# A change to a kernel

A Trainium2 kernel in Tile for eight cores. Each change is traced through the code before it is run; then its result is given, and at the end why.

## The inputs

From the reference program:

~~~python
kernel_name = 'mk_xattn_ffn_d1_seqx_r8_9f8753'
~~~

The reference program's inputs, by name, type and shape, before any split over the cores:

~~~text
x: bfloat16 [8, 256, 128]
ctx_512: bfloat16 [8, 1601, 64]
L0_xattn_Wq: bfloat16 [128, 128]
L0_xattn_bq: bfloat16 [128]
L0_xattn_Wk: bfloat16 [64, 128]
L0_xattn_bk: bfloat16 [128]
L0_xattn_Wv: bfloat16 [64, 128]
L0_xattn_bv: bfloat16 [128]
L0_ffn_norm_weight: bfloat16 [128]
L0_ffn_router_w: bfloat16 [8, 128]
L0_ffn_sw1: bfloat16 [128, 512]
L0_ffn_sb1: bfloat16 [512]
L0_ffn_sw2: bfloat16 [512, 128]
L0_ffn_sb2: bfloat16 [128]
L0_ffn_ew1: bfloat16 [8, 128, 512]
L0_ffn_eb1: bfloat16 [8, 512]
L0_ffn_ew2: bfloat16 [8, 512, 128]
L0_ffn_eb2: bfloat16 [8, 128]
~~~

## The kernel

This version passes the check below.

~~~python
import concourse.bass as bass
from concourse import mybir
from concourse.libnrt import (
    PhysicalAddress,
    get_dma_mask_from_physical,
    logical_to_physical_core_id,
)
BF = mybir.dt.bfloat16
F32 = mybir.dt.float32
ALU = mybir.AluOpType
ACT = mybir.ActivationFunctionType
X = mybir.AxisListType.X
LK = 1601
NT = 13
LAST = LK - 12 * 128
def input_shard_spec():
    ax = ("core_a", "core_b", "hbm")
    return {"x": (ax, None, None), "ctx_512": (ax, None, None)}
def kernel(tc, ins, outs):
    nc = tc.nc
    pe, act, dve, pool_e, sp = nc.tensor, nc.scalar, nc.vector, nc.gpsimd, nc.sync
    ins = {k: v[tuple(slice(None) for _ in v.shape)] for k, v in ins.items()}
    out = outs[0][:, :, :]
    x, ctx = ins["x"], ins["ctx_512"]
    ET = mybir.EngineType
    def row(name):
        return ins[name].rearrange("(o f) -> o f", o=1)
    with (
        nc.allow_non_contiguous_dma(reason="small vectors"),
        tc.sbuf_pool(name="sb", bufs=1) as sb,
        tc.sbuf_pool(name="rot", bufs=4) as rot,
        tc.psum_pool(name="psA", bufs=4) as psA,
        tc.psum_pool(name="psB", bufs=3) as psB,
        tc.psum_pool(name="psC", bufs=1) as psC,
        tc.manual_schedule(engines={ET.PE, ET.Activation, ET.DVE, ET.Pool}),
    ):
        x_sb = sb.tile([128, 2, 128], BF, name="x_sb")
        ctx_sb = sb.tile([128, NT + 1, 64], BF, name="ctx_sb")
        wq = sb.tile([128, 128], BF, name="wq")
        wk = sb.tile([128, 128], BF, name="wk")
        bq = sb.tile([128, 1], BF, name="bq")
        wvb = sb.tile([65, 129], BF, name="wvb")
        vec = sb.tile([128, 128], BF, name="vec")
        cb2 = sb.tile([128, 128], BF, name="cb2")
        b1r = sb.tile([128, 512], BF, name="b1r")
        w1s = [sb.tile([128, n, 512], BF, name=f"w1_{k}") for k, n in enumerate((1, 2, 2, 2, 2))]
        w2s = [sb.tile([128, n, 4, 128], BF, name=f"w2_{k}") for k, n in enumerate((1, 2, 2, 2, 2))]
        def load_experts(g):
            if g == 0:
                sp.dma_start(out=w1s[0][:, 0, :], in_=ins["L0_ffn_sw1"])
                sp.dma_start(
                    out=w2s[0][:, 0, :, :], in_=ins["L0_ffn_sw2"].rearrange("(p b) o -> p b o", b=4)
                )
            else:
                es = slice(2 * g - 2, 2 * g)
                sp.dma_start(out=w1s[g][:], in_=ins["L0_ffn_ew1"][es].rearrange("e d h -> d e h"))
                sp.dma_start(
                    out=w2s[g][:], in_=ins["L0_ffn_ew2"][es].rearrange("e (p b) o -> p e b o", b=4)
                )
        warm = sb.tile([128, 512], BF, name="warm")
        dve.memset(warm[:], 0.0)
        dve.memset(wk[64:128, :], 0.0)
        dve.memset(vec[:], 0.0)
        dve.memset(cb2[:], 0.0)
        act.preload_act_table_set("natural_log_exp_and_others")
        sp.dma_start(out=x_sb[:], in_=x[0].rearrange("(p i) d -> p i d", i=2))
        pool_e.dma_start(out=wq[:], in_=ins["L0_xattn_Wq"])
        pool_e.memset(ctx_sb[0:LAST, 13, :], 0.0)
        sp.dma_start(out=wk[0:64, :], in_=ins["L0_xattn_Wk"])
        sp.dma_start(
            out=ctx_sb[:, 0:12, :], in_=ctx[0, 0:1536, :].rearrange("(p j) d -> p j d", j=12)
        )
        pool_e.memset(b1r[:], 0.0)
        sp.dma_start(out=bq[:], in_=ins["L0_xattn_bq"].rearrange("(p f) -> p f", f=1))
        sp.dma_start(out=ctx_sb[0:LAST, 12, :], in_=ctx[0, 1536:LK, :])
        sp.dma_start(out=wvb[0:64, 0:128], in_=ins["L0_xattn_Wv"])
        sp.dma_start(out=wvb[64:65, 0:128], in_=row("L0_xattn_bv"))
        sp.dma_start(out=vec[0:8, :], in_=ins["L0_ffn_router_w"])
        sp.dma_start(out=vec[8:9, :], in_=row("L0_ffn_norm_weight"))
        sp.dma_start(out=b1r[0:8, :], in_=ins["L0_ffn_eb1"])
        sp.dma_start(out=b1r[8:9, :], in_=row("L0_ffn_sb1"))
        load_experts(1)
        load_experts(2)
        sp.dma_start(out=cb2[0:8, :], in_=ins["L0_ffn_eb2"])
        sp.dma_start(out=cb2[8:9, :], in_=row("L0_ffn_sb2"))
        load_experts(3)
        load_experts(4)
        load_experts(0)
        ident = sb.tile([128, 128], BF, name="ident")
        identf = sb.tile([128, 128], F32, name="identf")
        ctxT = sb.tile([65, NT * 128], BF, name="ctxT")
        ctx65 = sb.tile([128, NT, 65], BF, name="ctx65")
        cbarT = sb.tile([65, 2, 128], F32, name="cbarT")
        wvf = sb.tile([65, 129], F32, name="wvf")
        eps = sb.tile([128, 1], F32, name="eps")
        eps2 = sb.tile([128, 1], F32, name="eps2")
        every = sb.tile([128, 8, 256], BF, name="every")
        comb = sb.tile([128, 2, 128], F32, name="comb")
        corr = sb.tile([128, 128], F32, name="corr")
        r8 = sb.tile([128, 2, 8], F32, name="r8")
        pool_e.memset(ident[:], 0.0)
        pool_e.affine_select(
            out=ident[:], in_=ident[:], compare_op=ALU.not_equal, fill=1.0, base=0,
            pattern=[[-1, 128]], channel_multiplier=1,
        )
        act.activation(ctxT[64:65, :], warm[64:65, 0:1].to_broadcast([1, NT * 128]), ACT.Exp)
        dve.memset(eps[:], 1e-5)
        dve.memset(eps2[:], 1e-13)
        dve.memset(wvb[0:64, 128:129], 0.0)
        dve.memset(wvb[64:65, 128:129], 1.0)
        pool_e.memset(ctx65[:, :, 64:65], 1.0)
        pool_e.tensor_copy(ctx65[:, 0:4, 0:64], ctx_sb[:, 0:4, :])
        pool_e.tensor_copy(ctx65[:, 4:8, 0:64], ctx_sb[:, 4:8, :])
        pool_e.tensor_copy(ctx65[:, 8:12, 0:64], ctx_sb[:, 8:12, :])
        pool_e.tensor_copy(ctx65[0:LAST, 12, 0:64], ctx_sb[0:LAST, 12, :])
        pool_e.tensor_copy(wvf[:], wvb[:])
        pool_e.tensor_copy(identf[:], ident[:])
        pool_e.memset(comb[:], 0.0)
        pool_e.memset(comb[:, :, 8:9], 1.0)
        pool_e.memset(corr[:], 0.0)
        pool_e.memset(every[:], 0.0)
        pool_e.memset(r8[:], -1.0)
        def warm_up(*widths):
            wp = psC.tile([128, 512], F32, name="wp", tag="c")
            for w in widths:
                pe.matmul(wp[:, 0:w], lhsT=warm[:, 0:128], rhs=warm[:, 0:w], start=True, stop=True)
        warm_up(512, 512, 512, 512, 512, 128)
        st = sb.tile([128, 2, 6], F32, name="st")
        mv = sb.tile([128, 2, 2], F32, name="mv")
        rstd = sb.tile([128, 2], F32, name="rstd")
        xn = sb.tile([128, 2, 128], BF, name="xn")
        xnT = sb.tile([128, 256], BF, name="xnT")
        qs = sb.tile([128, 256], BF, name="qs")
        m_sb = sb.tile([128, 128], BF, name="m_sb")
        bqk = sb.tile([128, 1], F32, name="bqk")
        wqkT = sb.tile([128, 256], BF, name="wqkT")
        def ctx_t(a, b, tp=None, o=0):
            tp = tp or psA.tile([128, 1024], BF, name="tp", tag="a")
            for j in range(a, b):
                n = LAST if j == 12 else 128
                pe.transpose(
                    tp[:, (o + j - a) * 128 : (o + j - a) * 128 + n],
                    ctx_sb[0:n, j : j + 2, :].rearrange("p j d -> p (j d)"), ident[0:n, 0:n],
                )
            return tp
        def ctx_copy(tp, a, b):
            w = min(LK, b * 128) - a * 128
            dve.tensor_copy(ctxT[0:64, a * 128 : a * 128 + w], tp[0:64, 0:w])
        def ln1(i):
            dve.bn_stats(out=st[:, i, :], in_=x_sb[:, i, :])
            dve.bn_aggr(out=mv[:, i, :], in_=st[:, i, :])
            act.activation(rstd[:, i : i + 1], mv[:, i, 1:2], ACT.Ln, bias=eps[:])
            act.activation(rstd[:, i : i + 1], rstd[:, i : i + 1], ACT.Exp, scale=-0.5)
        def ln1_apply(i):
            dve.tensor_scalar(
                xn[:, i, :], x_sb[:, i, :], mv[:, i, 0:1], rstd[:, i : i + 1],
                op0=ALU.subtract, op1=ALU.mult,
            )
        def query_t(i):
            xp = psC.tile([128, 128], BF, name="xp", tag="c")
            pe.transpose(xp[:], xn[:, i, :], ident[:])
            return xp
        def query_copy(i, xp):
            dve.tensor_copy(xnT[:, i * 128 : (i + 1) * 128], xp[:])
        def query(i):
            qp = psC.tile([128, 128], F32, name="qp", tag="c")
            pe.matmul(
                qp[:], lhsT=m_sb[:], rhs=xnT[:, i * 128 : (i + 1) * 128], start=True, stop=True
            )
            return qp
        ln1(0)
        wp1 = psB.tile([128, 256], BF, name="wp1", tag="b")
        pe.transpose(wp1[:, 0:128], wq[:], ident[:])
        pe.transpose(wp1[:, 128:256], wk[:], ident[:])
        act.copy(wqkT[:], wp1[:])
        ln1(1)
        ln1_apply(0)
        warm_up(256)
        tp0 = ctx_t(0, 2)
        xp = query_t(0)
        mp = psB.tile([128, 129], F32, name="mp", tag="b")
        pe.matmul(mp[:, 0:128], lhsT=wqkT[:, 0:128], rhs=wqkT[:, 128:256], start=True, stop=True)
        pe.matmul(mp[:, 128:129], lhsT=wqkT[:, 128:256], rhs=bq[:], start=True, stop=True)
        ctx_t(2, 4, tp0, 2)
        query_copy(0, xp)
        act.copy(m_sb[:], mp[:, 0:128])
        act.copy(bqk[:], mp[:, 128:129])
        ln1_apply(1)
        ctx_copy(tp0, 0, 4)
        tp1 = ctx_t(4, 6)
        qp = query(0)
        act.activation(qs[:, 0:128], qp[:], ACT.Identity, bias=bqk[:])
        ctx_t(6, 8, tp1, 2)
        ctx_copy(tp1, 4, 8)
        pT = sb.tile([128, 2, NT, 128], BF, name="pT")
        groups = ((0, 4), (4, 8), (8, 12), (12, 13))
        def exps(i, g):
            a, b = groups[g]
            n0 = LAST if a == 12 else 128
            sp_ = psB.tile([128, 512], F32, name="sp_", tag="b")
            for j in range(a, b):
                n = LAST if j == 12 else 128
                pe.matmul(
                    sp_[0:n, (j - a) * 128 : (j - a + 1) * 128],
                    lhsT=ctxT[:, j * 128 : j * 128 + n], rhs=qs[0:65, i * 128 : (i + 1) * 128],
                    start=True, stop=True,
                )
            act.activation(
                pT[0:n0, i, a:b, :],
                sp_[0:n0, 0 : 128 * (b - a)].rearrange("p (j q) -> p j q", q=128), ACT.Exp,
            )
        cbs, ovs = {}, {}
        def pv(i, g):
            a, b = groups[g]
            if g == 0:
                cbs[i] = psA.tile([65, 128], F32, name="cb", tag="a")
            for j in range(a, b):
                n = LAST if j == 12 else 128
                pe.matmul(
                    cbs[i][:], lhsT=ctx65[0:n, j, :], rhs=pT[0:n, i, j, :],
                    start=(j == 0), stop=(j == 12),
                )
        def attn(i):
            dve.tensor_copy(cbarT[:, i, :], cbs[i][:])
            ovs[i] = psA.tile([128, 129], F32, name="ov", tag="a")
            pe.matmul(ovs[i][:], lhsT=cbarT[:, i, :], rhs=wvf[:], start=True, stop=True)
        x2 = sb.tile([128, 2, 128], F32, name="x2")
        rs = sb.tile([128, 2], F32, name="rs")
        xn2 = sb.tile([128, 2, 128], F32, name="xn2")
        st2 = sb.tile([128, 2, 6], F32, name="st2")
        mv2 = sb.tile([128, 2, 2], F32, name="mv2")
        rstd2 = sb.tile([128, 2], F32, name="rstd2")
        vT = sb.tile([128, 9], F32, name="vT")
        hT = sb.tile([128, 256], BF, name="hT")
        hTf = sb.tile([128, 256], F32, name="hTf")
        def residual(i):
            dve.reciprocal(rs[:, i : i + 1], ovs[i][:, 128:129])
            residual2(i)
        def residual2(i):
            dve.scalar_tensor_tensor(
                x2[:, i, :], ovs[i][:, 0:128], rs[:, i : i + 1], x_sb[:, i, :],
                op0=ALU.mult, op1=ALU.add,
            )
        def stats2(i):
            dve.bn_stats(out=st2[:, i, :], in_=x2[:, i, :])
            dve.bn_aggr(out=mv2[:, i, :], in_=st2[:, i, :])
        def norm_act(i):
            act.activation(
                rstd2[:, i : i + 1], mv2[:, i, 1:2], ACT.Ln, bias=eps2[:], scale=1.0 + 1e-8
            )
            act.activation(rstd2[:, i : i + 1], rstd2[:, i : i + 1], ACT.Exp, scale=-0.5)
        def norm_dve(i):
            dve.tensor_scalar(
                xn2[:, i, :], x2[:, i, :], mv2[:, i, 0:1], rstd2[:, i : i + 1],
                op0=ALU.subtract, op1=ALU.mult,
            )
        def normed(i):
            qsl = slice(i * 128, (i + 1) * 128)
            hp = psB.tile([128, 128], F32, name="hp", tag="b")
            pe.transpose(hp[:], xn2[:, i, :], identf[:])
            act.activation(hT[:, qsl], hp[:], ACT.Copy, scale=vT[:, 8:9])
            yield
            act.activation(hTf[:, qsl], hp[:], ACT.Copy, scale=vT[:, 8:9])
            yield
        pr = sb.tile([128, 2, 8], F32, name="pr")
        t8 = sb.tile([128, 2, 8], F32, name="t8")
        pm = sb.tile([128, 2, 8], F32, name="pm")
        den = sb.tile([128, 2], F32, name="den")
        cT = sb.tile([128, 256], BF, name="cT")
        def router(i):
            lg = psC.tile([128, 8], F32, name="lg", tag="c")
            pe.matmul(
                lg[:], lhsT=hTf[:, i * 128 : (i + 1) * 128], rhs=vT[:, 0:8], start=True, stop=True
            )
            yield
            act.activation(pr[:, i, :], lg[:], ACT.Exp, scale=-1.0)
            yield
            dve.tensor_scalar(pr[:, i, :], pr[:, i, :], 1.0, None, op0=ALU.add)
            yield
            dve.reciprocal(pr[:, i, :], pr[:, i, :])
            yield
            dve.max(out=t8[:, i, :], in_=pr[:, i, :])
            yield
            dve.tensor_copy(r8[:, i, 0:2], t8[:, i, 0:2])
            dve.scalar_tensor_tensor(
                den[:, i : i + 1], t8[:, i, 0:1], 1e-6, t8[:, i, 1:2], op0=ALU.add, op1=ALU.add
            )
            yield
            dve.match_replace(
                out=pm[:, i, :], in_to_replace=r8[:, i, :], in_values=pr[:, i, :], imm_value=-2.0
            )
            dve.reciprocal(den[:, i : i + 1], den[:, i : i + 1])
            yield
            dve.scalar_tensor_tensor(
                comb[:, i, 0:8], pm[:, i, :], 0.0, pr[:, i, :], op0=ALU.is_lt, op1=ALU.mult
            )
            yield
            dve.tensor_scalar(
                comb[:, i, 0:8], comb[:, i, 0:8], den[:, i : i + 1], None, op0=ALU.mult
            )
            yield
        def comb_t(i):
            cp = psC.tile([128, 128], F32, name="cp", tag="c")
            pe.transpose(cp[:], comb[:, i, :], identf[:])
            act.copy(cT[:, i * 128 : (i + 1) * 128], cp[:])
        b1f = sb.tile([128, 4, 9], F32, name="b1f")
        b1h = sb.tile([128, 4, 9], BF, name="b1h")
        nb1 = sb.tile([128, 4, 9], F32, name="nb1")
        acc = sb.tile([128, 2, 128], F32, name="acc")
        mine = sb.tile([128, 2, 128], BF, name="mine")
        def weights(e):
            k, s = (0, 0) if e == 8 else (e // 2 + 1, e % 2)
            return w1s[k][:, s, :].rearrange("d (p b) -> d b p", b=4), w2s[k][:, s, :, :]
        def pair_weights(e):
            w1e, w2e = w1s[e // 2 + 1], w2s[e // 2 + 1]
            return w1e[:].rearrange("d s (p b) -> d s b p", b=4), w2e[:]
        def act_blocks(e):
            return 1 if e in (0, 1) else 3 if e in (4, 5, 8) else 2
        class Pair:
            def __init__(self, e):
                self.e = e
                self.hps, self.hs, self.eo = {}, {}, None
            def up(self, i):
                w1e, _ = pair_weights(self.e)
                self.hps[i] = [
                    psA.tile([128, 2, 2, 128], F32, name="hps", tag="a") for _ in range(2)
                ]
                for s in range(2):
                    for b in range(4):
                        pe.matmul(
                            self.hps[i][b // 2][:, s, b % 2, :], lhsT=w1e[:, s, b, :],
                            rhs=hT[:, i * 128 : (i + 1) * 128], start=True, stop=True,
                        )
            def relu(self, i):
                e, na = self.e, act_blocks(self.e)
                self.hs[i] = rot.tile([128, 4, 2, 128], BF, name="hs", tag="hs")
                for s in range(2):
                    for b in range(na):
                        act.activation(
                            self.hs[i][:, b, s, :], self.hps[i][0][:, s, b, :], ACT.Relu,
                            bias=b1f[:, b, e + s : e + s + 1],
                        )
                for h, lo, hi in ((1, 2, 4), (0, na, 2)):
                    if lo < hi:
                        dve.tensor_tensor(
                            self.hs[i][:, lo:hi, :, :].rearrange("p b s q -> p s b q"),
                            self.hps[i][h][:, :, lo - 2 * h : hi - 2 * h, :],
                            nb1[:, lo:hi, e : e + 2].rearrange("p b s -> p s b").unsqueeze(3)
                            .to_broadcast([128, 2, hi - lo, 128]),
                            op=ALU.max,
                        )
            def down(self, i):
                _, w2e = pair_weights(self.e)
                if self.eo is None:
                    self.eo = psB.tile([128, 2, 2, 128], F32, name="eo", tag="b")
                for s in range(2):
                    for b in range(4):
                        pe.matmul(
                            self.eo[:, s, i, :], lhsT=self.hs[i][:, b, s, :], rhs=w2e[:, s, b, :],
                            start=(b == 0), stop=(b == 3),
                        )
            def combine(self):
                e = self.e
                part = rot.tile([128, 2, 2, 128], F32, name="part2", tag="part2")
                dve.tensor_tensor(
                    part[:], self.eo[:],
                    comb[:, :, e : e + 2].rearrange("p i s -> p s i").unsqueeze(3)
                    .to_broadcast([128, 2, 2, 128]),
                    op=ALU.mult,
                )
                for s in range(2):
                    pool_e.tensor_tensor(
                        acc[:], (x2 if e + s == 0 else acc)[:], part[:, s, :, :], op=ALU.add
                    )
        class Job:
            def __init__(self, e):
                self.e = e
                self.na = act_blocks(e)
            def up(self):
                w1e, _ = weights(self.e)
                self.hs = rot.tile([128, 4, 256], BF, name="hs", tag="hs")
                self.hps = [psA.tile([128, 2, 256], F32, name="hps", tag="a") for _ in range(2)]
                for b in range(4):
                    pe.matmul(
                        self.hps[b // 2][:, b % 2, :], lhsT=w1e[:, b, :], rhs=hT[:],
                        start=True, stop=True,
                    )
            def relu(self):
                na = self.na
                for h, lo, hi in ((1, max(na, 2), 4), (0, na, 2)):
                    if lo < hi:
                        dve.tensor_tensor(
                            self.hs[:, lo:hi, :], self.hps[h][:, lo - 2 * h : hi - 2 * h, :],
                            nb1[:, lo:hi, self.e : self.e + 1].to_broadcast([128, hi - lo, 256]),
                            op=ALU.max,
                        )
                for b in range(na):
                    act.activation(
                        self.hs[:, b, :], self.hps[b // 2][:, b % 2, :], ACT.Relu,
                        bias=b1f[:, b, self.e : self.e + 1],
                    )
            def down(self):
                _, w2e = weights(self.e)
                self.eo = psB.tile([128, 2, 128], F32, name="eo", tag="b")
                for i in range(2):
                    for b in range(4):
                        pe.matmul(
                            self.eo[:, i, :], lhsT=self.hs[:, b, i * 128 : (i + 1) * 128],
                            rhs=w2e[:, b, :], start=(b == 0), stop=(b == 3 and self.e != 8),
                        )
                    if self.e == 8:
                        pe.matmul(
                            self.eo[:, i, :], lhsT=cT[:, i * 128 : (i + 1) * 128], rhs=cb2c[:],
                            start=False, stop=True,
                        )
            def combine(self, how="pool"):
                e = self.e
                if how == "add":
                    dve.tensor_tensor(acc[:], self.eo[:], acc[:], op=ALU.add)
                elif how == "pool":
                    part = rot.tile([128, 2, 128], F32, name="part", tag="part")
                    dve.tensor_tensor(
                        part[:], self.eo[:], comb[:, :, e : e + 1].to_broadcast([128, 2, 128]),
                        op=ALU.mult,
                    )
                    pool_e.tensor_tensor(
                        acc[:], (x2 if e == 0 else acc)[:], part[:], op=ALU.add
                    )
                else:
                    for i in range(2):
                        dve.scalar_tensor_tensor(
                            (mine if how == "out" else acc)[:, i, :], self.eo[:, i, :],
                            comb[:, i, e : e + 1], acc[:, i, :], op0=ALU.mult, op1=ALU.add,
                        )
        cb2c = sb.tile([128, 128], BF, name="cb2c")
        def fix_biases():
            cp = psC.tile([128, 9], F32, name="cp", tag="c")
            for e in range(9):
                _, w2e = weights(e)
                for b in range(act_blocks(e), 4):
                    pe.matmul(
                        cp[:, e : e + 1], lhsT=w2e[:, b, :], rhs=b1h[:, b, e : e + 1],
                        start=(b == act_blocks(e)), stop=(b == 3),
                    )
            act.copy(corr[:, 0:9], cp[:])
            yield
            cq = psC.tile([128, 128], F32, name="cq", tag="c")
            pe.transpose(cq[:], corr[:], identf[:])
            dve.tensor_tensor(cb2c[:], cq[:], cb2[:], op=ALU.add)
        def load_vectors():
            vtp = psC.tile([128, 128], BF, name="vtp", tag="c")
            pe.transpose(vtp[:], vec[:], ident[:])
            dve.tensor_copy(vT[:], vtp[:, 0:9])
        def load_biases():
            btp = psC.tile([128, 4, 128], BF, name="btp", tag="c")
            b1v = b1r[:].rearrange("e (p b) -> e b p", b=4)
            for b in range(4):
                pe.transpose(btp[:, b, :], b1v[:, b, :], ident[:])
            dve.tensor_copy(b1f[:], btp[:, :, 0:9])
            pool_e.tensor_copy(b1h[:], b1f[:])
            pool_e.tensor_scalar(nb1[:], b1f[:], -1.0, None, op0=ALU.mult)
        gate = tc.collective(replica_groups=[list(range(8))], shared_outs=[every[:]], sems=1)
        cc = gate.__enter__()
        good = sb.tile([128, 2], F32, name="good")
        total = sb.tile([1, 2], F32, name="total")
        bad = sb.tile([1, 1], mybir.dt.int32, name="bad")
        onesf = sb.tile([128, 128], F32, name="onesf")
        pool_e.memset(onesf[:], 1.0)
        def count_bad():
            dve.tensor_scalar(good[:], rs[:], 1e-30, 1e30, op0=ALU.max, op1=ALU.min)
            dve.tensor_tensor(good[:], good[:], rs[:], op=ALU.is_equal)
            yield
            gp = psC.tile([128, 2], F32, name="gp", tag="c")
            pe.matmul(gp[:], lhsT=onesf[:], rhs=good[:], start=True, stop=True)
            yield
            act.copy(total[:], gp[0:1, :])
            pool_e.tensor_tensor(total[:, 0:1], total[:, 0:1], total[:, 1:2], op=ALU.add)
            pool_e.tensor_scalar(bad[:], total[:, 0:1], -1.0, 256.0, op0=ALU.mult, op1=ALU.add)
        def drain(gen, n=99):
            for _ in range(n):
                if next(gen, 0) == 0:
                    return
        exps(0, 0)
        xp = query_t(1)
        query_copy(1, xp)
        tp2 = ctx_t(8, 13)
        exps(0, 1)
        ctx_copy(tp2, 8, 13)
        qp = query(1)
        dve.tensor_scalar(qs[:, 128:256], qp[:], bqk[:], None, op0=ALU.add)
        exps(0, 2)
        pv(0, 0)
        exps(0, 3)
        load_vectors()
        pv(0, 1)
        exps(1, 0)
        load_biases()
        exps(1, 1)
        pv(0, 2)
        pv(0, 3)
        attn(0)
        exps(1, 2)
        residual(0)
        stats2(0)
        pv(1, 0)
        exps(1, 3)
        norm_act(0)
        pv(1, 1)
        pv(1, 2)
        pv(1, 3)
        attn(1)
        dve.reciprocal(rs[:, 1:2], ovs[1][:, 128:129])
        norm_dve(0)
        residual2(1)
        stats2(1)
        warm_up(512, 512)
        h0, h1 = normed(0), normed(1)
        r0, r1, cb, fix = router(0), router(1), count_bad(), fix_biases()
        pa, pb = Pair(0), Pair(2)
        jobs = [Job(e) for e in (4, 5, 6, 8, 7)]
        next(h0)
        norm_act(1)
        pa.up(0)
        next(h0)
        norm_dve(1)
        next(r0)
        pb.up(0)
        pa.relu(0)
        next(h1)
        next(r0)
        pb.relu(0)
        pa.down(0)
        pa.up(1)
        next(h1)
        drain(r0, 3)
        pa.relu(1)
        next(r1)
        pb.down(0)
        pb.up(1)
        next(r1)
        drain(r0, 3)
        pb.relu(1)
        pa.down(1)
        jobs[0].up()
        for _ in range(8):
            drain(r0, 1)
            drain(r1, 1)
        jobs[0].relu()
        pa.combine()
        next(cb)
        pb.down(1)
        jobs[1].up()
        comb_t(0)
        jobs[1].relu()
        jobs[0].down()
        pb.combine()
        jobs[2].up()
        comb_t(1)
        jobs[2].relu()
        jobs[0].combine()
        jobs[1].down()
        next(fix)
        jobs[3].up()
        drain(cb, 1)
        jobs[1].combine()
        jobs[3].relu()
        jobs[2].down()
        drain(fix, 1)
        jobs[4].up()
        drain(cb, 1)
        jobs[4].relu()
        jobs[2].combine()
        jobs[3].down()
        n_bad = nc.values_load(
            bad[:], engines=[ET.PE, ET.Activation, ET.DVE, ET.Pool], min_val=0, max_val=256,
            skip_runtime_bounds_check_because="a count of 256 rows",
        )
        jobs[4].down()
        jobs[3].combine("add")
        jobs[4].combine("out")
        with tc.If(n_bad > 0, preferred_fallthrough_block=False):
            cm = sb.tile([128, 4], F32, name="cm")
            nm = sb.tile([128, 1], BF, name="nm")
            for i in range(2):
                qsl = slice(i * 128, (i + 1) * 128)
                for c in range(4):
                    w = min(512, LK - c * 512)
                    sc = psA.tile([128, 512], F32, name="sc", tag="a")
                    pe.matmul(
                        sc[:, 0:w], lhsT=qs[0:64, qsl], rhs=ctxT[0:64, c * 512 : c * 512 + w],
                        start=True, stop=True,
                    )
                    dve.tensor_reduce(cm[:, c : c + 1], sc[:, 0:w], axis=X, op=ALU.max)
                dve.tensor_reduce(nm[:], cm[:], axis=X, op=ALU.max, negate=True)
                np_ = psB.tile([65, 128], F32, name="np_", tag="b")
                pe.matmul(np_[64:65, :], lhsT=nm[:], rhs=ident[:], start=True, stop=True)
                act.copy(qs[64:65, qsl], np_[64:65, :])
            for i in range(2):
                for g in range(4):
                    exps(i, g)
                    pv(i, g)
                attn(i)
                residual(i)
                stats2(i)
                norm_act(i)
                norm_dve(i)
                drain(normed(i))
                for _ in router(i):
                    pass
                comb_t(i)
            for e in (0, 1, 2, 3, 4, 5, 6, 8, 7):
                job = Job(e)
                job.up()
                job.relu()
                job.down()
                job.combine("pool" if e == 0 else "add" if e == 8 else "out" if e == 7 else "stt")
        ov_out = out.flatten().rearrange("(r p f) -> p r f", r=8, p=128)
        mine_f = mine[:].rearrange("p i f -> p (i f)")
        if True:
            for arm in tc.SwitchCoreId([mybir.EngineType.Pool]):
                rank = arm.logical % 8
                if rank == 0:
                    cc.wait_entry_barrier(synchronizes=[every[:]])
                    inc = 0
                    for r in range(1, 8):
                        src = logical_to_physical_core_id(arm.logical + r, arm.node_id_4)
                        inc += bin(get_dma_mask_from_physical(src, arm.pa.phys)).count("1")
                    cc.wait_inc(cc.sems[0], inc, acquire=[every[:]])
                else:
                    root = logical_to_physical_core_id(arm.logical - rank, arm.node_id_4)
                    pa = PhysicalAddress.from_phys(root, node_id=arm.node_id_4)
                    cc.remote_dma(
                        every[:, rank, :], mine_f, remote_sem=cc.sems[0], pid=pa.pnc,
                        routing_id=pa.rid,
                        dma_engine_mask=get_dma_mask_from_physical(arm.pa.phys, root),
                    )
        gate.__exit__(None, None, None)
        sp.dma_start(out=ov_out[:, 0, :], in_=mine_f)
        sp.dma_start(out=ov_out[:, 1:8, :], in_=every[:, 1:8, :])
~~~

## The check

Each version is built for the chip and then run in the instruction-level simulator with its race detector on. The run must end, and the outputs must be finite and agree with the reference within bounds. A version can fail by a data race, a semaphore race, a deadlock, NaN or inf, wrong values, a read of memory that it has not written, or a refusal by the build. The simulator fills memory that was never written with NaN and refuses most reads of bytes that still belong to an earlier tile. Tile gives a tile its slot at its first write; tiles of one tag take their slots in the order in which the code first writes them, while other ready work may be reordered; a deadlock over slots is found when the kernel is built.

## Change 1, to the kernel above

~~~diff
--- before.py
+++ after.py
@@ -39,7 +39,8 @@
         wq = sb.tile([128, 128], BF, name="wq")
         wk = sb.tile([128, 128], BF, name="wk")
         bq = sb.tile([128, 1], BF, name="bq")
-        wvb = sb.tile([65, 129], BF, name="wvb")
+        wvb = sb.tile([128, 128], BF, name="wvb")
+        bvb = sb.tile([128, 128], BF, name="bvb")
         vec = sb.tile([128, 128], BF, name="vec")
         cb2 = sb.tile([128, 128], BF, name="cb2")
         b1r = sb.tile([128, 512], BF, name="b1r")
@@ -61,6 +62,7 @@
         dve.memset(warm[:], 0.0)
         dve.memset(wk[64:128, :], 0.0)
         dve.memset(vec[:], 0.0)
+        dve.memset(wvb[64:128, :], 0.0)
         dve.memset(cb2[:], 0.0)
         act.preload_act_table_set("natural_log_exp_and_others")
         sp.dma_start(out=x_sb[:], in_=x[0].rearrange("(p i) d -> p i d", i=2))
@@ -73,8 +75,8 @@
         pool_e.memset(b1r[:], 0.0)
         sp.dma_start(out=bq[:], in_=ins["L0_xattn_bq"].rearrange("(p f) -> p f", f=1))
         sp.dma_start(out=ctx_sb[0:LAST, 12, :], in_=ctx[0, 1536:LK, :])
-        sp.dma_start(out=wvb[0:64, 0:128], in_=ins["L0_xattn_Wv"])
-        sp.dma_start(out=wvb[64:65, 0:128], in_=row("L0_xattn_bv"))
+        sp.dma_start(out=wvb[0:64, :], in_=ins["L0_xattn_Wv"])
+        sp.dma_start(out=bvb[:], in_=row("L0_xattn_bv").to_broadcast([128, 128]))
         sp.dma_start(out=vec[0:8, :], in_=ins["L0_ffn_router_w"])
         sp.dma_start(out=vec[8:9, :], in_=row("L0_ffn_norm_weight"))
         sp.dma_start(out=b1r[0:8, :], in_=ins["L0_ffn_eb1"])
@@ -89,9 +91,9 @@
         ident = sb.tile([128, 128], BF, name="ident")
         identf = sb.tile([128, 128], F32, name="identf")
         ctxT = sb.tile([65, NT * 128], BF, name="ctxT")
-        ctx65 = sb.tile([128, NT, 65], BF, name="ctx65")
-        cbarT = sb.tile([65, 2, 128], F32, name="cbarT")
-        wvf = sb.tile([65, 129], F32, name="wvf")
+        cbarT = sb.tile([128, 2, 128], BF, name="cbarT")
+        xb = sb.tile([128, 2, 128], F32, name="xb")
+        ones = sb.tile([128, 1], BF, name="ones")
         eps = sb.tile([128, 1], F32, name="eps")
         eps2 = sb.tile([128, 1], F32, name="eps2")
         every = sb.tile([128, 8, 256], BF, name="every")
@@ -103,17 +105,12 @@
             out=ident[:], in_=ident[:], compare_op=ALU.not_equal, fill=1.0, base=0,
             pattern=[[-1, 128]], channel_multiplier=1,
         )
-        act.activation(ctxT[64:65, :], warm[64:65, 0:1].to_broadcast([1, NT * 128]), ACT.Exp)
+        pool_e.memset(ctxT[64:65, :], 1.0)
         dve.memset(eps[:], 1e-5)
         dve.memset(eps2[:], 1e-13)
-        dve.memset(wvb[0:64, 128:129], 0.0)
-        dve.memset(wvb[64:65, 128:129], 1.0)
-        pool_e.memset(ctx65[:, :, 64:65], 1.0)
-        pool_e.tensor_copy(ctx65[:, 0:4, 0:64], ctx_sb[:, 0:4, :])
-        pool_e.tensor_copy(ctx65[:, 4:8, 0:64], ctx_sb[:, 4:8, :])
-        pool_e.tensor_copy(ctx65[:, 8:12, 0:64], ctx_sb[:, 8:12, :])
-        pool_e.tensor_copy(ctx65[0:LAST, 12, 0:64], ctx_sb[0:LAST, 12, :])
-        pool_e.tensor_copy(wvf[:], wvb[:])
+        dve.memset(ones[:], 1.0)
+        for i in range(2):
+            pool_e.tensor_tensor(xb[:, i, :], x_sb[:, i, :], bvb[:], op=ALU.add)
         pool_e.tensor_copy(identf[:], ident[:])
         pool_e.memset(comb[:], 0.0)
         pool_e.memset(comb[:, :, 8:9], 1.0)
@@ -192,6 +189,7 @@
         act.activation(qs[:, 0:128], qp[:], ACT.Identity, bias=bqk[:])
         ctx_t(6, 8, tp1, 2)
         ctx_copy(tp1, 4, 8)
+        tp2 = ctx_t(8, 11)
         pT = sb.tile([128, 2, NT, 128], BF, name="pT")
         groups = ((0, 4), (4, 8), (8, 12), (12, 13))
         def exps(i, g):
@@ -209,23 +207,27 @@
                 pT[0:n0, i, a:b, :],
                 sp_[0:n0, 0 : 128 * (b - a)].rearrange("p (j q) -> p j q", q=128), ACT.Exp,
             )
-        cbs, ovs = {}, {}
+        rs = sb.tile([128, 2], F32, name="rs")
+        cbs, sums, ovs = {}, {}, {}
         def pv(i, g):
             a, b = groups[g]
             if g == 0:
-                cbs[i] = psA.tile([65, 128], F32, name="cb", tag="a")
+                cbs[i] = psA.tile([128, 128], F32, name="cb", tag="a")
+                sums[i] = psA.tile([128, 1], F32, name="sum", tag="a")
             for j in range(a, b):
                 n = LAST if j == 12 else 128
+                flags = dict(start=(j == 0), stop=(j == 12))
+                pe.matmul(sums[i][:], lhsT=pT[0:n, i, j, :], rhs=ones[0:n, :], **flags)
                 pe.matmul(
-                    cbs[i][:], lhsT=ctx65[0:n, j, :], rhs=pT[0:n, i, j, :],
-                    start=(j == 0), stop=(j == 12),
+                    cbs[i][:], lhsT=ctx_sb[0:n, j : j + 2, :].rearrange("p j d -> p (j d)"),
+                    rhs=pT[0:n, i, j, :], **flags,
                 )
         def attn(i):
             dve.tensor_copy(cbarT[:, i, :], cbs[i][:])
-            ovs[i] = psA.tile([128, 129], F32, name="ov", tag="a")
-            pe.matmul(ovs[i][:], lhsT=cbarT[:, i, :], rhs=wvf[:], start=True, stop=True)
+            dve.reciprocal(rs[:, i : i + 1], sums[i][:])
+            ovs[i] = psA.tile([128, 128], F32, name="ov", tag="a")
+            pe.matmul(ovs[i][:], lhsT=cbarT[:, i, :], rhs=wvb[:], start=True, stop=True)
         x2 = sb.tile([128, 2, 128], F32, name="x2")
-        rs = sb.tile([128, 2], F32, name="rs")
         xn2 = sb.tile([128, 2, 128], F32, name="xn2")
         st2 = sb.tile([128, 2, 6], F32, name="st2")
         mv2 = sb.tile([128, 2, 2], F32, name="mv2")
@@ -234,11 +236,8 @@
         hT = sb.tile([128, 256], BF, name="hT")
         hTf = sb.tile([128, 256], F32, name="hTf")
         def residual(i):
-            dve.reciprocal(rs[:, i : i + 1], ovs[i][:, 128:129])
-            residual2(i)
-        def residual2(i):
             dve.scalar_tensor_tensor(
-                x2[:, i, :], ovs[i][:, 0:128], rs[:, i : i + 1], x_sb[:, i, :],
+                x2[:, i, :], ovs[i][:], rs[:, i : i + 1], xb[:, i, :],
                 op0=ALU.mult, op1=ALU.add,
             )
         def stats2(i):
@@ -481,25 +480,25 @@
                 if next(gen, 0) == 0:
                     return
         exps(0, 0)
+        ctx_t(11, 13, tp2, 3)
+        ctx_copy(tp2, 8, 13)
         xp = query_t(1)
         query_copy(1, xp)
-        tp2 = ctx_t(8, 13)
         exps(0, 1)
-        ctx_copy(tp2, 8, 13)
         qp = query(1)
         dve.tensor_scalar(qs[:, 128:256], qp[:], bqk[:], None, op0=ALU.add)
         exps(0, 2)
+        load_vectors()
         pv(0, 0)
         exps(0, 3)
-        load_vectors()
+        exps(1, 0)
         pv(0, 1)
-        exps(1, 0)
-        load_biases()
         exps(1, 1)
         pv(0, 2)
         pv(0, 3)
+        exps(1, 2)
+        load_biases()
         attn(0)
-        exps(1, 2)
         residual(0)
         stats2(0)
         pv(1, 0)
@@ -509,9 +508,8 @@
         pv(1, 2)
         pv(1, 3)
         attn(1)
-        dve.reciprocal(rs[:, 1:2], ovs[1][:, 128:129])
         norm_dve(0)
-        residual2(1)
+        residual(1)
         stats2(1)
         warm_up(512, 512)
         h0, h1 = normed(0), normed(1)
~~~

### Trace

1. The hunks, in the diff's order.
   - `wvb` goes from [65,129] to [128,128], and `bvb` [128,128] is new.
   - DVE gains `memset(wvb[64:128, :], 0.0)`.
   - The Wv DMA fills `wvb[0:64, :]`, and the bv DMA broadcasts to `bvb`.
   - `ctx65` and `wvf` go. `cbarT` becomes [128,2,128] bf16. `xb` and `ones` are new.
   - Row 64 of `ctxT` is now set by a Pool memset instead of an ACT Exp. Five Pool copies go and two Pool adds come.
   - `tp2 = ctx_t(8, 11)` moves earlier, and `ctx_t(11, 13, tp2, 3)` completes it later (tag "a").
   - `pv` gets a new tile `sum` (tag "a") and a new lhsT read straight from `ctx_sb`. `rs` is declared earlier and written in `attn`. `ov` shrinks to 128 columns.
   - `residual` uses `xb`, and `residual2` goes.
   - The driver order of `load_vectors`, `load_biases` and `exps` changes.

2. Weights and bias. Does every row of `wvb` have a writer? Rows 0 to 63 come from the Wv DMA and rows 64 to 127 from the DVE memset, which starts at partition 64. The `attn` matmul reads all 128 rows, both operands bf16. `bvb[:]` is written whole by one DMA whose source is a [1,128] row broadcast to 128; a source may repeat. Tile orders the Pool adds after it. These operands are closed.

3. `xb`. The sum x + bv replaces the former bias row. Previously row 64 of `cbarT` held the sum S and multiplied bv, so after division bv appeared once. Now (P·ctx·Wv)/S + (x + bv) has the same value. The Pool operands are all in SBUF, and the GPSIMD restriction on PSUM is not touched.

4. Row 64 of `ctxT`. The old value was exp(0) = 1; the new one is memset 1.0, over the same 1664 columns. It precedes the two `xb` adds in Pool's program, so `exps(0,0)` does not sit behind the bv DMA on Pool. `qs[64]` is zero on the normal path, because `wk[64:128]` is zero. Closed by `pool_e.memset(ctxT[64:65, :], 1.0)`.

5. `tp2` split. `ctx_t(8,11)` writes columns 0 to 383. The second call starts at o = 3: j = 11 goes to 384..511 and j = 12 to 512..576 (n = 65). `ctx_copy(tp2, 8, 13)` takes w = 1601 − 1024 = 577 columns, 0 to 576. Every column read has a writer. The odd count 65 only disturbs the half-word at column 577, which is not read.

6. Slots of tag "a", four of them. First writes run in this order: tp0, tp1, tp2, sum0 (its matmul precedes the cb one), cb0, ov0, sum1, cb1, ov1.
   - cb0 needs tp0's slot, which is released by `ctx_copy(tp0, 0, 4)`, earlier on DVE.
   - ov0 needs tp1's slot, released by its copy.
   - sum1 needs tp2's slot, and cb1 takes cb0's, released by the `cbarT` copy in `attn(0)`.
   - ov1 takes sum0's slot, released by the reciprocal in `attn(0)`.
   - The first `hps` tiles need ov0, sum1, cb1 and ov1, all read by earlier DVE instructions.

   No cycle appears.

7. Interleaved accumulation. `sums[i]` and `cbs[i]` are both open from j = 0 to 12, each with `start` only at j = 0. The Trainium skill's PSUM page says a first matmul clears bits over its whole bank and quadrants. Here each tile is padded to its own bank, so neither clears the other.

8. `rs`. It is written in `attn` from `sums[i]`, [128,1] over queries: lhsT is pT [n,128] and rhs is `ones[0:n]`. `ones` is memset by DVE. `residual` and `count_bad` read it afterwards. The shapes agree.

9. The new lhsT of `pv`: `ctx_sb[0:n, j : j + 2, :]`, giving 128 stationary columns. Columns 0..63 are block j and columns 64..127 are block j + 1.
   - First trip, j = 0: blocks 0 and 1, all rows written by the 0:12 DMA.
   - Middle trip, j = 6: blocks 6 and 7, written.
   - j = 11: n = 128, blocks 11 and 12. Which rows of block 12 are written?
   - Last trip, j = 12: n = 65, blocks 12 and 13, rows 0..64 of both, written by the DMA and the memset.

10. Writers of block 12. There is one: `sp.dma_start(out=ctx_sb[0:LAST, 12, :], ...)`, where LAST = 1601 − 1536 = 65. The Pool memset covers `ctx_sb[0:LAST, 13, :]` only. Rows 65 to 127 of block 12 have no writer anywhere, so the simulator holds NaN there.

11. Is that read already harmless in `ctx_t`? It reads the same bytes at j = 11, but as a transpose. Element (k, 64 + d) lands on output partition 64 + d, and even taken as a product with the identity it stays on partitions 64..127 of `tp`. `ctx_copy` reads `tp[0:64, ...]`. The NaN is dropped there, so that read gives no spread.

12. In `pv` the contraction runs over rows k = 0..127. For m in 64..127, cb[m, q] gains the sum over k of ctx_sb[k, 11:13][m] · pT[k, 11, q]. Rows 65..127 contribute NaN times a finite exponential, so cb[64:128, :] is NaN for all 128 queries. Rows 0..63 and the `sum` tile stay finite.

13. Do the zero rows of `wvb` remove it? `dve.tensor_copy(cbarT[:, i, :], cbs[i][:])` copies all 128 partitions. The `attn` matmul then contracts over all 128 rows: cbarT[64:128] = NaN against wvb[64:128] = 0. NaN times 0 is NaN, so the whole of `ov` is NaN. The zero padding neutralises finite neighbours only.

14. Onward: `residual` puts NaN in `x2`, then `bn_stats`, `xn2`, `hT` and `acc` follow, and `mine` goes to the output. `count_bad` looks only at `rs`, which is finite, so the recovery branch is not entered. That branch would repeat the same `pv`.

15. Driver order. `load_vectors` ahead of `pv(0,0)` uses tag "c" with one slot, after `query(1)` has been read by DVE. `load_biases` after `exps(1,2)` precedes the first use of `b1f` in `pa.relu(0)`. Both hold.

16. Weighing. Slots, banks, shapes and the bias algebra hold. The single fault is the j = 11 read of unwritten rows 65..127 of block 12, certain on every schedule and on every core. Its cause is an unwritten read, but the earlier transposes touch the same bytes without refusal, so the expected first sign is NaN in `cb`, `ov` and the output.

Verdict before the run: it produces NaN or inf (chance of passing: 4 in 100).

### Result

The version read memory that it had not written, or went out of bounds.

~~~text
concourse.bass_interp.WorkerFailure: Worker process crashed during simulation: 1 (exit code 1), 2 (exit code 1), 3 (exit code 1), 4 (exit code 1), 5 (exit code 1), 6 (exit code 1), 7 (exit code 1), 8 (exit code 1)
Worker 1 raised RuntimeError: Attempt to read data for sbuf tensor ctx_sb_112 (id: 7) accessed memory that's partially uninitialized
(The other workers' errors are in this exception's `raised`, and on stderr.)
~~~

## Trying a fix

Steps 9 to 12 found it: the message's "partially uninitialized" tensor `ctx_sb_112` is `ctx_sb`, read by `pv` at j = 11, where rows 65 to 127 of block 12 have no writer. All 8 workers stop on this common code. A full memset before the block's DMA supplies them.

~~~diff
--- before.py
+++ after.py
@@ -68,5 +68,5 @@
         sp.dma_start(out=x_sb[:], in_=x[0].rearrange("(p i) d -> p i d", i=2))
         pool_e.dma_start(out=wq[:], in_=ins["L0_xattn_Wq"])
-        pool_e.memset(ctx_sb[0:LAST, 13, :], 0.0)
+        pool_e.memset(ctx_sb[:, 12:14, :], 0.0)
         sp.dma_start(out=wk[0:64, :], in_=ins["L0_xattn_Wk"])
         sp.dma_start(
~~~

Every row that the 128-column stationary operand reads is now finite, so the zero rows 64 to 127 of `wvb` cancel the neighbour block. The block 12 DMA overlaps the memset on rows 0 to 64 and comes later in the program, so Tile orders it. No space is added. The remaining risk is one the crash hid: `cbarT` and `wvb` enter the product as bf16, and rounding could swap a router choice and exceed the bounds. Chance of passing: 85 in 100.

The patched version passed the check.

The pass confirms the unwritten rows as the fault, and the bf16 rounding that the forecast feared stayed within the bounds; the patched version was not run on a chip. It is a cure: the rows now hold zeros, and all of change 1 stays. It adds one ordering: the block 12 DMA now waits for the Pool memset. The try names the j = 11 read in `pv`, on all 8 workers, as a fact, but the message names only the tensor, and of the 8 workers' errors only worker 1's is printed.

## Why change 1 failed

The deciding rule is the check's: a read of unwritten memory by a matmul, unlike the reads of `ctx_sb` by this kernel's `pe.transpose` calls, fails. The old kernel's `pv` was protected because it read `ctx65`, one block per j, with only `0:LAST` rows at j = 12. Its transposes did read the unwritten rows, which the simulator let pass, and `ctx_copy` kept only `tp[0:64, ...]` of them.

On a chip (not run), finite leftovers whose sums stay finite would cancel too; leftover NaN or inf would not, through `cbarT` into `ov`.

The trace in hindsight. The forecast before the first run was right that the version fails and why, but not in the outcome: it expected NaN, while the message is a refused read. Steps 9 and 10 decided it.

Step 16 is false at "the expected first sign is NaN in `cb`, `ov` and the output": the simulator refused a read of `ctx_sb` itself. The step took the tolerance of the transposes to extend to the `pv` matmul.

Steps 12 to 14 follow NaN that the run did not reach. The pass of the patched version bears out the slot, bank and bias checks, and it showed no second fault.

To carry over. When a matmul operand is widened to take in a neighbouring block, list the writers of every row of that block at the trip where the row count is still full. Zeros in a later product, or a transpose tolerated over the same bytes, do not make an unwritten matmul operand acceptable to this check.
